# A change to a kernel

A Trainium2 kernel in raw Bass. Each change is traced through the code before it is run; then its result is given, and at the end why.

## The inputs

From the reference program:

~~~python
kernel_name = 'mk_gnn_preln_d2_gnn_r64_4edf25'
~~~

The reference program's inputs, by name, type and shape:

~~~text
x: float32 [100000, 64]
src: int32 [25000]
dst: int32 [25000]
edge_attr_32: float32 [25000, 32]
L0_gnn_W: float32 [64, 128]
L0_gnn_b: float32 [64]
L1_gnn_msg_w1: float32 [2, 96, 64]
L1_gnn_msg_b1: float32 [2, 64]
L1_gnn_msg_w2: float32 [2, 64, 64]
L1_gnn_msg_b2: float32 [2, 64]
L1_gnn_upd_w1: float32 [128, 64]
L1_gnn_upd_b1: float32 [64]
L1_gnn_upd_w2: float32 [64, 64]
L1_gnn_upd_b2: float32 [64]
~~~

## The kernel

This version passes the check below. Parts that the changes do not touch are left out, as marked.

~~~python
import concourse.bass as bass
from concourse import mybir
from collections import namedtuple
from contextlib import ExitStack
FP32 = mybir.dt.float32
I32 = mybir.dt.int32
BF16 = mybir.dt.bfloat16
ALU = mybir.AluOpType
ACT = mybir.ActivationFunctionType
AX = mybir.AxisListType
def gnn_program(nc, x, src, dst, edge_attr, gnn_w, gnn_b, msg_w1, msg_b1, msg_w2, msg_b2,
                upd_w1, upd_b1, upd_w2, upd_b2, out):
    N, D = x.shape
    E = src.shape[0]
    DE = edge_attr.shape[1]
    P = 128
    G = 16
    CHUNK = P * G
    NFULL = N // CHUNK
    STEPS = NFULL + 1
    PREST = (N - NFULL * CHUNK) // G
    assert PREST * G + NFULL * CHUNK == N
    Q = 4
    T = STEPS * Q
    assert (T - Q) * P < E <= T * P
    EPAD = T * P
    TF = E // P
    EREST = E - TF * P
    H = T // 2
    UNROLL = 4
    assert STEPS % UNROLL == 1
    GD = G * D
    QD = Q * D
    NBLK = GD // P
    R1 = D + 1
    EPS = 1e-5
    SENT = 1 << 17
    x1_d = nc.dram_tensor("x1_scratch", (N + EPAD, D), FP32, kind="Internal").ap()
    agg_d = nc.dram_tensor("agg_scratch", (N + EPAD, D), FP32, kind="Internal").ap()
    ctx = ExitStack()
    with ctx:
        def sb(name, shape, dt=FP32):
            return ctx.enter_context(nc.sbuf_tensor(name, shape, dt))
        def pb(name, cols):
            return ctx.enter_context(nc.psum_tensor(name, [P, cols], FP32))
        def sem(name):
            return ctx.enter_context(nc.semaphore(name))
        def sems(name, n):
            return [sem(f"{name}{k}") for k in range(n)]
        ident = sb("ident", [P, P])
        zeros = sb("zeros", [P, GD])
        ones = sb("ones", [1, P])
# ... lines 53 to 65 left out
        u1_bd = sb("u1_bd", [P, P])
        u2_bd = sb("u2_bd", [P, P])
        w1h = sb("w1h", [P, 2, P])
        w1e = sb("w1e", [P, Q, P])
# ... lines 70 to 72 left out
        w2u = sb("w2u", [P, D])
        b2c = sb("b2c", [D, 2])
        b2sum = sb("b2sum", [D, P])
        b2u = sb("b2u", [1, Q, D])
        b1c = sb("b1c", [P, 1])
        ub1c = sb("ub1c", [P, 1])
# ... lines 79 to 89 left out
        xin = [sb(f"xin{k}", [P, GD]) for k in range(UNROLL)]
        agg = [sb(f"agg{k}", [P, GD]) for k in range(2)]
        xc = [sb(f"xc{k}", [P, GD]) for k in range(2)]
        sq = sb("sq", [P, GD])
        h = [sb(f"h{k}", [P, GD]) for k in range(2)]
        hT = [sb(f"hT{k}", [P, GD]) for k in range(2)]
        xce = [sb(f"xce{k}", [P, QD]) for k in range(2)]
        sqe = sb("sqe", [P, QD])
        he = [sb(f"he{k}", [P, QD]) for k in range(2)]
        hTe = [sb(f"hTe{k}", [P, QD]) for k in range(2)]
        stats = sb("stats", [P, 3, G + Q])
        stat = stats[:, :, 0:G]
        state = stats[:, :, G:G + Q]
        eps = sb("eps", [P, 1])
        cols = [sb(f"cols{k}", [P, Q, 2]) for k in range(2)]
        same = [sb(f"same{k}", [P, Q, 2, P]) for k in range(2)]
        msg = [sb(f"msg{k}", [P, Q, R1]) for k in range(2)]
        run = [sb(f"run{k}", [P, Q, R1]) for k in range(2)]
        rdeg = sb("rdeg", [P, 2 * Q])
        ea = [sb(f"ea{k}", [P, Q * DE]) for k in range(UNROLL)]
        eaT = [sb(f"eaT{k}", [P, P]) for k in range(2)]
        hid = [sb(f"hid{k}", [P, Q * P]) for k in range(2)]
        psD = pb("psD", 512)
        psT = [pb(f"psT{k}", 512) for k in range(2)]
        psY = pb("psY", 1024)
        psE = pb("psE", 512)
        psR = pb("psR", 512)
        psH = pb("psH", 512)
        def wait(eng, s, value):
            if not isinstance(value, int) or value > 0:
                eng.wait_ge(s, value)
        def real(i):
            return not isinstance(i, int) or 0 <= i < STEPS
        def steps(eng, body, peel=2):
            turns = STEPS // UNROLL
            for u in range(UNROLL):
                body(u, 0, u)
            with eng.Fori(1, turns + 1 - peel) as k:
                for u in range(UNROLL):
                    body(k * UNROLL + u, k, u)
            for k in range(turns + 1 - peel, turns):
                for u in range(UNROLL):
                    body(k * UNROLL + u, k, u)
            body(STEPS - 1, turns, 0)
        FILLED_ROWS = 3
        psP = [psD, psH]
        w_loaded = sem("w_loaded")
# ... lines 137 to 156 left out
        a_stored = sems("a_stored", UNROLL)
        a_scat = sems("a_scat", UNROLL)
        b_x = sems("b_x", UNROLL)
        b_agg = sems("b_agg", 2)
        b_gath = sems("b_gath", UNROLL)
        b_ea = sems("b_ea", UNROLL)
        b_scat = sems("b_scat", UNROLL)
        b_stored = sems("b_stored", UNROLL)
        def stage(prefix, names):
            return namedtuple(prefix, names)(*(sem(f"{prefix}_{n}") for n in names))
        LN = ["sum", "xc", "sq", "ss", "std", "rstd", "h"]
        SEG = ["cols", "dstb", "same", "msg", "run_pe", "run", "deg", "rdeg", "rows"]
        ad = stage("ad", LN + ["tr0", "tr1", "hT0", "hT1", "y0", "y1", "x1_0", "x1"])
        ae = stage("ae", LN + SEG + ["tr", "hT", "w"])
        bd = stage("bd", LN + ["tr0", "tr1", "hT0", "hT1", "p0", "p1", "r0", "r1", "y0", "y1", "out"])
        be = stage("be", LN + SEG + ["tr", "hT", "eatr", "eaT", "hid_pe", "hid", "w"])
        fills = [(zeros, 0.0), (w_raw, 0.0), (u1_bd, 0.0), (u2_bd, 0.0), (w1h, 0.0), (w1e, 0.0), (ones, 1.0), (eps, EPS), (ones3, 1.0)]
        FILLED_ALL = FILLED_ROWS + len(fills)
        RUN_FILLED = 3
        W_DMAS = 2 * (2 + 2 + 2 + 2) + 2 * Q + 3
        SPARE_DMAS = -(-(EPAD // P) // G)
        block = ctx.enter_context(nc.Block())
        def node_chunk(t, i):
            return t[bass.ds(i * CHUNK, CHUNK), :].rearrange("(p g) d -> p (g d)", p=P)
        def node_rest(t):
            return t[NFULL * CHUNK:N, :].rearrange("(p g) d -> p (g d)", p=PREST)
        @block.sync
        def _(sp):
# ... lines 185 to 205 left out
            for a in range(2):
                lo = a * D
                for half in range(2):
                    sp.dma_start(w_raw[lo:lo + D, half, lo:lo + D], gnn_w[:, half * D:(half + 1) * D]
                                 ).then_inc(w_loaded, 16)
                sp.dma_start(u1_bd[lo:lo + D, lo:lo + D], upd_w1[0:D, :]).then_inc(w_loaded, 16)
                sp.dma_start(u2_bd[lo:lo + D, lo:lo + D], upd_w2[:, :]).then_inc(w_loaded, 16)
                for layer in range(2):
                    sp.dma_start(w1h[lo:lo + D, a, layer * D:(layer + 1) * D], msg_w1[layer, 0:D, :]
                                 ).then_inc(w_loaded, 16)
                sp.dma_start(ub1c[lo:lo + D, :], upd_b1.rearrange("(f o) -> f o", o=1)).then_inc(w_loaded, 16)
                sp.dma_start(b2c[:, a:a + 1], msg_b2[a, :].rearrange("(f o) -> f o", o=1)
                             ).then_inc(w_loaded, 16)
# ... lines 219 to 223 left out
            sp.dma_start(u1b[:, :], upd_w1[D:2 * D, :]).then_inc(w_loaded, 16)
            sp.dma_start(b1c[:, :], msg_b1.rearrange("l (f o) -> (l f) o", o=1)).then_inc(w_loaded, 16)
            def load_x(t, i, k, u, landed):
                if isinstance(i, int) and i == STEPS - 1:
                    sp.dma_start(xin[u][0:PREST, :], node_rest(t)).then_inc(landed[u], 16)
                else:
                    sp.dma_start(xin[u][:, :], node_chunk(t, i)).then_inc(landed[u], 16)
            def store_x(t, i, u, stored):
                if isinstance(i, int) and i == STEPS - 1:
                    sp.dma_start(node_rest(t), xin[u][0:PREST, :]).then_inc(stored[u], 16)
                else:
                    sp.dma_start(node_chunk(t, i), xin[u][:, :]).then_inc(stored[u], 16)
            load_x(x, 0, 0, 0, a_x)
            load_x(x, 1, 0, 1, a_x)
            load_x(x, 2, 0, 2, a_x)
# ... lines 239 to 244 left out
            def step_a(i, k, u):
                v = (u + 3) % UNROLL
                kv = k + (u + 3) // UNROLL
                if real(i - 1):
                    sp.wait_ge(a_stored[v], kv * 16)
                    sp.sem_inc(x1_landed, 1)
                if real(i + 3):
                    load_x(x, i + 3, kv, v, a_x)
                if isinstance(i, int) and i == STEPS - 1:
                    sp.dma_start(node_rest(agg_d), zeros[0:PREST, :]).then_inc(agg_zeroed, 16)
                else:
                    sp.dma_start(node_chunk(agg_d, i), zeros[:, :]).then_inc(agg_zeroed, 16)
                sp.wait_ge(ad.x1, i + 1)
                store_x(x1_d, i, u, a_stored)
            steps(sp, step_a)
            sp.wait_ge(a_stored[(STEPS - 1) % UNROLL], 16 * ((STEPS - 1) // UNROLL + 1))
            sp.sem_inc(x1_landed, 1)
            for u in range(UNROLL):
                sp.wait_ge(a_scat[u], 16 * Q * ((STEPS - 1 - u) // UNROLL + 1))
            def step_ea(i, k, u):
                wait(sp, be.eatr, i - UNROLL + 1)
                if isinstance(i, int) and i == STEPS - 1:
                    e0 = i * Q * P
                    nf = TF - i * Q
                    sp.dma_start(ea[u][:, 0:nf * DE].rearrange("p (q c) -> p q c", c=DE),
                                 edge_attr[e0:e0 + nf * P, :].rearrange("(q p) c -> p q c", p=P)
                                 ).then_inc(b_ea[u], 16)
                    sp.dma_start(ea[u][0:EREST, nf * DE:(nf + 1) * DE], edge_attr[e0 + nf * P:E, :]
                                 ).then_inc(b_ea[u], 16)
                else:
                    sp.dma_start(ea[u][:, :].rearrange("p (q c) -> p q c", c=DE),
                                 edge_attr[bass.ds(i * (Q * P), Q * P), :].rearrange("(q p) c -> p q c", p=P)
                                 ).then_inc(b_ea[u], 16)
            steps(sp, step_ea)
            def load_agg(i, s):
                sp.wait_ge(agg_landed, sp.value_load(need[0:1, 1, bass.ds(i, 1)], min_val=1, max_val=STEPS))
                if isinstance(i, int) and i == STEPS - 1:
                    sp.dma_start(agg[s][0:PREST, :], node_rest(agg_d)).then_inc(b_agg[s], 16)
                else:
                    sp.dma_start(agg[s][:, :], node_chunk(agg_d, i)).then_inc(b_agg[s], 16)
            load_x(x1_d, 0, 0, 0, b_x)
            load_agg(0, 0)
            load_x(x1_d, 1, 0, 1, b_x)
            load_x(x1_d, 2, 0, 2, b_x)
            def step_b(i, k, u):
                v = (u + 3) % UNROLL
                kv = k + (u + 3) // UNROLL
                wait(sp, b_stored[v], kv * 16)
                if real(i + 3):
                    load_x(x1_d, i + 3, kv, v, b_x)
                if not (isinstance(i, int) and i + 1 >= STEPS):
                    wait(sp, bd.p1, i)
                    load_agg(i + 1 if not isinstance(i, int) or i + 1 < NFULL else STEPS - 1, (u + 1) % 2)
                sp.wait_ge(bd.out, i + 1)
                store_x(out, i, u, b_stored)
            steps(sp, step_b)
            for u in range(UNROLL):
                sp.wait_ge(b_stored[u], 16 * ((STEPS - 1 - u) // UNROLL + 1))
        def norm_sum(dve, s, i, xv, st):
            wait(dve, s.xc, i)
            nc.vector.tensor_reduce(st[:, 0, :], xv, AX.X, ALU.add).then_inc(s.sum, 1)
        def norm_center(dve, s, i, xv, st, centered):
            n = xv.shape[1]
            wait(dve, s.h, i - 1)
            dve.wait_ge(s.sum, i + 1)
            nc.vector.scalar_tensor_tensor(out=centered[:, :].rearrange("p (g d) -> p g d", d=D),
                                           in0=st[:, 0, :].unsqueeze(2).to_broadcast([P, n, D]), scalar=-1.0 / D,
                                           in1=xv, op0=ALU.mult, op1=ALU.add).then_inc(s.xc, 1)
        def norm_square(act, s, i, centered, squared):
            act.wait_ge(s.xc, i + 1)
            wait(act, s.ss, i)
            nc.scalar.activation(squared[:, :], centered[:, :], ACT.Square, scale=D ** -0.5).then_inc(s.sq, 1)
        def norm_var(dve, s, i, squared, st):
            dve.wait_ge(s.sq, i + 1)
            nc.vector.tensor_reduce(st[:, 1, :], squared[:, :].rearrange("p (g d) -> p g d", d=D), AX.X,
                                    ALU.add).then_inc(s.ss, 1)
        def norm_std(act, s, i, st):
            act.wait_ge(s.ss, i + 1)
            nc.scalar.activation(st[:, 1, :], st[:, 1, :], ACT.Sqrt, bias=eps[:, 0:1]).then_inc(s.std, 1)
        def norm_rstd(dve, s, i, st):
            dve.wait_ge(s.std, i + 1)
            nc.vector.reciprocal(st[:, 2, :], st[:, 1, :]).then_inc(s.rstd, 1)
        def norm_relu(dve, s, i, centered, st, to, done=None):
            n = st.shape[2]
            dve.wait_ge(s.rstd, i + 1)
            nc.vector.scalar_tensor_tensor(out=to[:, :].rearrange("p (g d) -> p g d", d=D),
                                           in0=centered[:, :].rearrange("p (g d) -> p g d", d=D), scalar=0.0,
                                           in1=st[:, 2, :].unsqueeze(2).to_broadcast([P, n, D]),
                                           op0=ALU.max, op1=ALU.mult).then_inc(done or s.h, 1)
        def transposes(to, of, n, done):
            for j in range(n):
                last = nc.tensor.transpose(to[:, j * P:(j + 1) * P], of[:, j * P:(j + 1) * P], ident[:, :])
            last.then_inc(done, 1)
        def dst_columns(i, b):
            return nc.vector.tensor_copy(cols[b][:, :, :], dst_pair[:, bass.ds(i * Q, Q), :])
        def dst_rows(pe, s, i, b):
            pe.wait_ge(s.cols, i + 1)
            wait(pe, s.same, i)
            for q in range(Q):
                last = nc.tensor.transpose(psD[:, q * P:(q + 1) * P], cols[b][:, q, 0:1].to_broadcast([P, P]),
                                           ident[:, :])
            last.then_inc(s.dstb, 1)
        def dst_compare(dve, s, i, b):
            dve.wait_ge(s.dstb, i + 1)
            wait(dve, s.run_pe, Q * (i - 1))
            nc.vector.tensor_tensor(
                same[b][:, :, :, :],
                psD[:, :].rearrange("p (q o e) -> p q o e", q=Q, o=1).to_broadcast([P, Q, 2, P]),
                cols[b][:, :, :].unsqueeze(3).to_broadcast([P, Q, 2, P]), ALU.is_equal).then_inc(s.same, 1)
        def dst_sums(pe, s, i, b, tiles=range(Q)):
            pe.wait_ge(s.same, i + 1)
            pe.wait_ge(s.msg, i + 1)
            for q in tiles:
                to = psR[:, q * R1:(q + 1) * R1]
                before = run[b][:, q - 1, :] if q else run[1 - b][:, Q - 1, :]
                wait(pe, s.run, i * Q + q)
                nc.tensor.matmul(to, same[b][:, q, 0, :], msg[b][:, q, :], start=True, stop=False)
                nc.tensor.matmul(to, same[b][:, q, 1, :], before, start=False, stop=True).then_inc(s.run_pe, 1)
        def dst_sums_out(act, s, i, b, tiles):
            wait(act, s.rows, i - 1)
            for q in tiles:
                act.wait_ge(s.run_pe, i * Q + q + 1)
                nc.scalar.copy(run[b][:, q, :], psR[:, q * R1:(q + 1) * R1]).then_inc(s.run, 1)
        def dst_rows_out(dve, s, i, b, op, by):
            dve.wait_ge(s.run, (i + 1) * Q)
            nc.vector.tensor_scalar(rdeg[:, 0:Q], run[b][:, :, D], by, None, op).then_inc(s.deg, 1)
            dve.wait_ge(s.deg, i + 1)
            nc.vector.reciprocal(rdeg[:, Q:2 * Q], rdeg[:, 0:Q]).then_inc(s.rdeg, 1)
            dve.wait_ge(s.rdeg, i + 1)
            nc.vector.tensor_tensor(edge_rows[:, bass.ds(i * QD, QD)].rearrange("p (q d) -> p q d", d=D),
                                    run[b][:, :, 0:D], rdeg[:, Q:2 * Q].unsqueeze(2).to_broadcast([P, Q, D]),
                                    ALU.mult).then_inc(s.rows, 1)
# ... lines 377 to 387 left out
            def gather(table, j, landed):
                wait(pool, landed[j % UNROLL], 16 * Q * (j // UNROLL))
                for t in range(j * Q, (j + 1) * Q):
                    nc.gpsimd.indirect_dma_start(
                        out=edge_rows[:, t * D:(t + 1) * D], out_offset=None, in_=table,
                        in_offset=bass.IndirectOffsetOnAxis(ap=src_idx[:, t:t + 1], axis=0)
                    ).then_inc(landed[j % UNROLL], 16)
            def scatter(table, j, landed, op):
                wait(pool, landed[j % UNROLL], 16 * Q * (j // UNROLL))
                for t in range(j * Q, (j + 1) * Q):
                    nc.gpsimd.indirect_dma_start(
                        out=table, out_offset=bass.IndirectOffsetOnAxis(ap=end_idx[:, t:t + 1], axis=0),
                        in_=edge_rows[:, t * D:(t + 1) * D], in_offset=None, compute_op=op
                    ).then_inc(landed[j % UNROLL], 16)
# ... lines 402 to 428 left out
        def _(dve):
# ... lines 430 to 485 left out
            dve.wait_ge(need_ready, 7)
            nc.vector.tensor_reduce(need_f[:, 1, :], less[:, :, :], AX.X, ALU.add).then_inc(need_ready, 1)
            dve.wait_ge(need_ready, 8)
            nc.vector.tensor_scalar(need[:, :, :], need_f[:, :, :], 1.0, None, ALU.max).then_inc(need_ready, 1)
            dve.wait_ge(w_loaded, 16 * W_DMAS)
            nc.vector.tensor_tensor(b2sum[:, :], b2c[:, 0:1].to_broadcast([D, P]), b2c[:, 1:2].to_broadcast([D, P]),
                                    ALU.add).then_inc(w_prep, 1)
            dve.wait_ge(w_pe, 1)
            nc.vector.tensor_copy(w_bd[:, :, :], psT[0][:, 0:2 * P].rearrange("p (a c) -> p a c", a=2)
                                  ).then_inc(w_prep, 1)
            nc.vector.tensor_copy(w2t[:, :], psT[1][0:D, 0:P]).then_inc(w_prep, 1)
            dve.wait_ge(w_pe, 2)
            nc.vector.tensor_copy(w2u[:, :], psY[:, 0:D]).then_inc(w_prep, 1)
            nc.vector.tensor_copy(b2u[:, :, :], psY[0:1, D:2 * D].unsqueeze(1).to_broadcast([1, Q, D])
                                  ).then_inc(w_prep, 1)
            def edge_view(i):
                return edge_rows[:, bass.ds(i * QD, QD)].rearrange("p (q d) -> p q d", d=D)
            def node_view(u):
                return xin[u][:, :].rearrange("p (g d) -> p g d", d=D)
            def sums_a(i, k, u):
                if real(i):
                    dve.wait_ge(a_x[u], 16 * (k + 1))
                    norm_sum(dve, ad, i, node_view(u), stat)
                    dve.wait_ge(a_gath[u], 16 * Q * (k + 1))
                    norm_sum(dve, ae, i, edge_view(i), state)
            def center_a(i, u):
                if real(i):
                    norm_center(dve, ad, i, node_view(u), stat, xc[u % 2])
                    norm_center(dve, ae, i, edge_view(i), state, xce[u % 2])
            def columns(s, i, b):
                if real(i):
                    dst_columns(i, b).then_inc(s.cols, 1)
            columns(ae, 0, 0)
            sums_a(0, 0, 0)
            center_a(0, 0)
            sums_a(1, 0, 1)
            def step_a(i, k, u):
# ... lines 523 to 528 left out
                norm_rstd(dve, ae, i, stats)
                wait(dve, ad.tr1, i - 1)
                norm_relu(dve, ae, i, xc[b], stat, h[b], ad.h)
                wait(dve, ae.tr, i - 1)
                norm_relu(dve, ae, i, xce[b], state, he[b])
                sums_a(i + 2, k + (u + 2) // UNROLL, (u + 2) % UNROLL)
# ... lines 535 to 538 left out
            dst_rows_out(dve, ae, STEPS - 1, 0, ALU.max, 1.0)
            def sums_be(i, k, u):
                if real(i):
                    dve.wait_ge(b_gath[u], 16 * Q * (k + 1))
                    norm_sum(dve, be, i, edge_view(i), state)
            def center_be(i, b):
                if real(i):
                    norm_center(dve, be, i, edge_view(i), state, xce[b])
            columns(be, 0, 0)
            sums_be(0, 0, 0)
            center_be(0, 0)
            sums_be(1, 0, 1)
            def step_be(i, k, u):
                b = u % 2
                norm_var(dve, be, i, sqe, state)
                center_be(i + 1, 1 - b)
                norm_rstd(dve, be, i, state)
                dst_compare(dve, be, i, b)
                columns(be, i + 1, 1 - b)
                wait(dve, be.tr, i - 1)
                norm_relu(dve, be, i, xce[b], state, he[b])
                sums_be(i + 2, k + (u + 2) // UNROLL, (u + 2) % UNROLL)
                if real(i - 2):
                    dst_rows_out(dve, be, i - 2, b, ALU.add, 1e-8)
            steps(dve, step_be)
            dst_rows_out(dve, be, STEPS - 2, 1, ALU.add, 1e-8)
            dst_rows_out(dve, be, STEPS - 1, 0, ALU.add, 1e-8)
            def sums_bd(i, k, u):
                if real(i):
                    dve.wait_ge(b_x[u], 16 * (k + 1))
                    norm_sum(dve, bd, i, node_view(u), stat)
            def center_bd(i, u):
                if real(i):
                    norm_center(dve, bd, i, node_view(u), stat, xc[u % 2])
            def finish_bd(i, u):
                if real(i):
                    dve.wait_ge(bd.y1, i + 1)
                    nc.vector.tensor_tensor(xin[u][:, :], psY[:, :], xin[u][:, :], ALU.add).then_inc(bd.out, 1)
            sums_bd(0, 0, 0)
            center_bd(0, 0)
            sums_bd(1, 0, 1)
            def step_bd(i, k, u):
                norm_var(dve, bd, i, sq, stat)
                center_bd(i + 1, (u + 1) % UNROLL)
                norm_rstd(dve, bd, i, stat)
                wait(dve, bd.tr1, i - 1)
                norm_relu(dve, bd, i, xc[u % 2], stat, h[u % 2])
                sums_bd(i + 2, k + (u + 2) // UNROLL, (u + 2) % UNROLL)
                finish_bd(i - 1, (u - 1) % UNROLL)
            steps(dve, step_bd)
            finish_bd(STEPS - 1, 0)
        @block.scalar
        def _(act):
            def node_square(s, i, b):
                if real(i):
                    norm_square(act, s, i, xc[b], sq)
            def edge_square(s, i, b):
                if real(i):
                    norm_square(act, s, i, xce[b], sqe)
            def transposed_out(s, i, b, half):
                act.wait_ge((s.tr0, s.tr1)[half], i + 1)
                nc.scalar.copy(hT[b][:, half * 512:(half + 1) * 512], psT[half][:, :]
                               ).then_inc((s.hT0, s.hT1)[half], 1)
            def x1_out(i, u, half):
                if real(i):
                    act.wait_ge((ad.y0, ad.y1)[half], i + 1)
                    nc.scalar.copy(xin[u][:, half * 512:(half + 1) * 512], psY[:, half * 512:(half + 1) * 512]
                                   ).then_inc((ad.x1_0, ad.x1)[half], 1)
            def msg_a(i, b):
                act.wait_ge(ae.w, i + 1)
                wait(act, ae.run_pe, Q * (i - 1))
                if isinstance(i, int) and i < 2:
                    act.wait_ge(run_filled, RUN_FILLED)
                nc.scalar.copy(msg[b][:, :, 0:D], psH[:, 0:QD].rearrange("p (q d) -> p q d", d=D)
                               ).then_inc(ae.msg, 1)
            node_square(ad, 0, 0)
            edge_square(ae, 0, 0)
            def step_a(i, k, u):
# ... lines 617 to 621 left out
                if real(i - 1):
# ... lines 623 to 625 left out
                    x1_out(i - 1, (u - 1) % UNROLL, 1)
                wait(act, ad.y1, i - 1)
                transposed_out(ad, i, b, 0)
                act.wait_ge(ae.tr, i + 1)
                wait(act, ae.w, i - 1)
                nc.scalar.copy(hTe[b][:, :], psE[:, 0:QD]).then_inc(ae.hT, 1)
                transposed_out(ad, i, b, 1)
                msg_a(i, b)
            steps(act, step_a)
            dst_sums_out(act, ae, STEPS - 1, 0, range(Q))
            for half in range(2):
                x1_out(STEPS - 1, 0, half)
            edge_square(be, 0, 0)
            def step_be(i, k, u):
                b = u % 2
                norm_std(act, be, i, state)
                edge_square(be, i + 1, 1 - b)
                if real(i - 1):
                    dst_sums_out(act, be, i - 1, 1 - b, range(Q))
                act.wait_ge(be.eatr, i + 1)
                wait(act, be.hid_pe, i - 1)
                nc.scalar.copy(hTe[b][:, :], psE[:, 0:QD]).then_inc(be.hT, 1)
                nc.scalar.copy(eaT[b][:, :], psE[:, QD:QD + P]).then_inc(be.eaT, 1)
                act.wait_ge(be.hid_pe, i + 1)
                wait(act, be.w, i - 1)
                nc.scalar.activation(hid[b][:, :], psH[:, :], ACT.Relu, bias=b1c[:, 0:1]).then_inc(be.hid, 1)
                act.wait_ge(be.w, i + 1)
                wait(act, be.run_pe, Q * (i - 1))
                nc.scalar.copy(msg[b][:, :, 0:D], psY[:, 0:QD].rearrange("p (q d) -> p q d", d=D)
                               ).then_inc(be.msg, 1)
            steps(act, step_be)
            dst_sums_out(act, be, STEPS - 1, 0, range(Q))
            node_square(bd, 0, 0)
            def step_bd(i, k, u):
                b = u % 2
                norm_std(act, bd, i, stat)
                node_square(bd, i + 1, 1 - b)
                wait(act, bd.p1, i - 1)
                for half in range(2):
                    transposed_out(bd, i, b, half)
                for half in range(2):
                    act.wait_ge((bd.p0, bd.p1)[half], i + 1)
                    wait(act, (bd.y0, bd.y1)[half], i)
                    nc.scalar.activation(hid[half][:, :], psP[half][:, :], ACT.Relu, bias=ub1c[:, 0:1]
                                         ).then_inc((bd.r0, bd.r1)[half], 1)
            steps(act, step_bd)
        @block.tensor
        def _(pe):
            pe.wait_ge(pool_const, 6)
            for k, to in enumerate((psH, psE, psR)):
                pe.wait_ge(rows_conv, k + 1)
                for a in range(2):
                    last = nc.tensor.transpose(to[:, a * H:(a + 1) * H], rows_f[k][:, a * P:(a + 1) * P],
                                               ident[0:H, 0:H])
                last.then_inc(idxT, 1)
            pe.wait_ge(w_loaded, 16 * W_DMAS)
            for half in range(2):
                nc.tensor.transpose(psT[0][:, half * P:(half + 1) * P], w_raw[:, half, :], ident[:, :])
            nc.tensor.transpose(psT[1][0:D, 0:P], w2[:, :], ident[:, :]).then_inc(w_pe, 1)
            pe.wait_ge(w_prep, 3)
            nc.tensor.matmul(psY[:, 0:D], w2t[:, :], u1b[:, :], start=True, stop=True)
            nc.tensor.matmul(psY[:, D:2 * D], b2sum[:, :], u1b[:, :], start=True, stop=True).then_inc(w_pe, 1)
            pe.wait_ge(w_prep, 5)
            pe.wait_ge(idx_ready, 2)
            def norm_transposes(s, i, b):
                pe.wait_ge(s.h, i + 1)
                for half in range(2):
                    wait(pe, (s.hT0, s.hT1)[half], i)
                    transposes(psT[half], h[b][:, half * 512:(half + 1) * 512], 4, (s.tr0, s.tr1)[half])
            def by_nodes(s, i, half, source, weights, bias, ready, done, read, add=None):
                to = psY[:, half * 512:(half + 1) * 512]
                wait(pe, read, i)
                nc.tensor.matmul(to, ones3[:, :], bias3[:, bias, :], start=True, stop=False)
                if add is not None:
                    nc.tensor.matmul(to, ident[:, :], add[:, half * 512:(half + 1) * 512], start=False, stop=False)
                pe.wait_ge(ready, i + 1)
                for j in range(4):
                    last = nc.tensor.matmul(to[:, j * P:(j + 1) * P], source[:, j * P:(j + 1) * P], weights,
                                            start=False, stop=j == 3)
                last.then_inc(done, 1)
            pe.wait_ge(bias_moved, 16 * 6)
            dst_rows(pe, ae, 0, 0)
            def step_a(i, k, u):
                b = u % 2
                norm_transposes(ad, i, b)
                pe.wait_ge(ae.h, i + 1)
                wait(pe, ae.hT, i)
                transposes(psE[:, 0:QD], he[b], 2, ae.tr)
                if real(i + 1):
                    dst_rows(pe, ae, i + 1, 1 - b)
                pe.wait_ge(ae.hT, i + 1)
                wait(pe, ae.msg, i)
                for j in range(2):
                    last = nc.tensor.matmul(psH[:, j * P:(j + 1) * P], hTe[b][:, j * P:(j + 1) * P],
                                            w_bd[:, 1, :], start=True, stop=True)
                last.then_inc(ae.w, 1)
                for half in range(2):
                    by_nodes(ad, i, half, hT[b][:, half * 512:(half + 1) * 512], w_bd[:, 0, :], 0,
                             (ad.hT0, ad.hT1)[half], (ad.y0, ad.y1)[half], (ad.x1_0, ad.x1)[half], xin[u])
                    dst_sums(pe, ae, i, b, range(2 * half, 2 * half + 2))
            steps(pe, step_a)
            dst_rows(pe, be, 0, 0)
            def step_be(i, k, u):
                b = u % 2
                pe.wait_ge(be.h, i + 1)
                wait(pe, be.eaT, i)
                transposes(psE[:, 0:QD], he[b], 2, be.tr)
                pe.wait_ge(b_ea[u], 16 * (k + 1) if not (isinstance(i, int) and i == STEPS - 1) else 16 * (k + 2))
                transposes(psE[:, QD:QD + P], ea[u], 1, be.eatr)
                if real(i + 1):
                    dst_rows(pe, be, i + 1, 1 - b)
                pe.wait_ge(be.hT, i + 1)
                wait(pe, be.hid, i)
                for a in range(2):
                    nc.tensor.matmul(psH[:, a * QD:(a + 1) * QD], w1h[:, a, :], hTe[b][:, :], start=a == 0,
                                     stop=False)
                pe.wait_ge(be.eaT, i + 1)
                for q in range(Q):
                    at = ((q % 2) * 2 + q // 2) * P
                    last = nc.tensor.matmul(psH[:, at:at + P], w1e[:, q, :], eaT[b][:, :], start=False,
                                            stop=q == Q - 1)
                last.then_inc(be.hid_pe, 1)
                wait(pe, be.msg, i)
                nc.tensor.matmul(psY[:, 0:QD], ones[0:1, :], b2u[0:1, :, :], start=True, stop=False)
                pe.wait_ge(be.hid, i + 1)
                for q in range(Q):
                    at = ((q % 2) * 2 + q // 2) * P
                    last = nc.tensor.matmul(psY[:, q * D:(q + 1) * D], hid[b][:, at:at + P], w2u[:, :],
                                            start=False, stop=q == Q - 1)
                last.then_inc(be.w, 1)
                dst_sums(pe, be, i, b)
            steps(pe, step_be)
            def step_bd(i, k, u):
                b = u % 2
                norm_transposes(bd, i, b)
                pe.wait_ge(b_agg[b], 16 * (k * 2 + u // 2 + 1))
                for half in range(2):
                    pe.wait_ge((bd.hT0, bd.hT1)[half], i + 1)
                    wait(pe, (bd.r0, bd.r1)[half], i)
                    nc.tensor.matmul(psP[half][:, :], u1_bd[:, :], hT[b][:, half * 512:(half + 1) * 512],
                                     start=True, stop=False)
                    for j in range(4):
                        at = half * 512 + j * P
                        last = nc.tensor.matmul(psP[half][:, j * P:(j + 1) * P], agg[b][:, at:at + P],
                                                ident[:, :], start=False, stop=j == 3)
                    last.then_inc((bd.p0, bd.p1)[half], 1)
                for half in range(2):
                    by_nodes(bd, i, half, hid[half], u2_bd[:, :], 1, (bd.r0, bd.r1)[half],
                             (bd.y0, bd.y1)[half], bd.out)
            steps(pe, step_bd)
_INS = ['x', 'src', 'dst', 'edge_attr_32', 'L0_gnn_W', 'L0_gnn_b', 'L1_gnn_msg_w1', 'L1_gnn_msg_b1',
        'L1_gnn_msg_w2', 'L1_gnn_msg_b2', 'L1_gnn_upd_w1', 'L1_gnn_upd_b1', 'L1_gnn_upd_w2', 'L1_gnn_upd_b2']
def kernel(**inputs):
    import numpy as _np
    import concourse.bacc as _bacc
    from concourse import mybir as _mybir
    from concourse.bass_utils import run_bass_kernel_spmd as _run
    nc = _bacc.Bacc("TRN2", target_bir_lowering=False, num_devices=1)
    arrays, args = {}, []
    for name in _INS:
        a = _np.ascontiguousarray(inputs[name])
        arrays[f"in_{name}"] = a
        args.append(nc.dram_tensor(f"in_{name}", a.shape, _mybir.dt.from_np(a.dtype), kind="ExternalInput").ap())
    shape = inputs['x'].shape
    args.append(nc.dram_tensor("out", shape, _mybir.dt.float32, kind="ExternalOutput").ap())
    gnn_program(nc, *args)
    r = _run(nc, [arrays], core_ids=[0])
    return r.results[0]["out"]
~~~

## The check

Each version is built for the chip and then run in the instruction-level simulator with its race detector on. The run must end, and the outputs must be finite and agree with the reference within bounds. A version can fail by a data race, a semaphore race, a deadlock, NaN or inf, wrong values, a read of memory that it has not written, or a refusal by the build. The simulator fills memory that was never written with NaN and refuses most reads of bytes that still belong to an earlier tile.

## Change 1, to the kernel above

~~~diff
--- before.py
+++ after.py
@@ -108,6 +108,7 @@
         rdeg = sb("rdeg", [P, 2 * Q])
         ea = [sb(f"ea{k}", [P, Q * DE]) for k in range(UNROLL)]
         eaT = [sb(f"eaT{k}", [P, P]) for k in range(2)]
+        res = [sb(f"res{k}", [P, GD]) for k in range(2)]
         hid = [sb(f"hid{k}", [P, Q * P]) for k in range(2)]
         psD = pb("psD", 512)
         psT = [pb(f"psT{k}", 512) for k in range(2)]
@@ -120,8 +121,10 @@
                 eng.wait_ge(s, value)
         def real(i):
             return not isinstance(i, int) or 0 <= i < STEPS
-        def steps(eng, body, peel=2):
+        def steps(eng, body, peel=2, lead=0, lag=0):
             turns = STEPS // UNROLL
+            for i in range(-lead, 0):
+                body(i, i // UNROLL, i % UNROLL)
             for u in range(UNROLL):
                 body(u, 0, u)
             with eng.Fori(1, turns + 1 - peel) as k:
@@ -130,7 +133,8 @@
             for k in range(turns + 1 - peel, turns):
                 for u in range(UNROLL):
                     body(k * UNROLL + u, k, u)
-            body(STEPS - 1, turns, 0)
+            for i in range(STEPS - 1, STEPS + lag):
+                body(i, i // UNROLL, i % UNROLL)
         FILLED_ROWS = 3
         psP = [psD, psH]
         w_loaded = sem("w_loaded")
@@ -168,7 +172,7 @@
         SEG = ["cols", "dstb", "same", "msg", "run_pe", "run", "deg", "rdeg", "rows"]
         ad = stage("ad", LN + ["tr0", "tr1", "hT0", "hT1", "y0", "y1", "x1_0", "x1"])
         ae = stage("ae", LN + SEG + ["tr", "hT", "w"])
-        bd = stage("bd", LN + ["tr0", "tr1", "hT0", "hT1", "p0", "p1", "r0", "r1", "y0", "y1", "out"])
+        bd = stage("bd", LN + ["tr0", "tr1", "hT0", "hT1", "p0", "p1", "r0", "r1", "y0", "y1", "out0", "out"])
         be = stage("be", LN + SEG + ["tr", "hT", "eatr", "eaT", "hid_pe", "hid", "w"])
         fills = [(zeros, 0.0), (w_raw, 0.0), (u1_bd, 0.0), (u2_bd, 0.0), (w1h, 0.0), (w1e, 0.0), (ones, 1.0), (eps, EPS), (ones3, 1.0)]
         FILLED_ALL = FILLED_ROWS + len(fills)
@@ -228,11 +232,11 @@
                     sp.dma_start(xin[u][0:PREST, :], node_rest(t)).then_inc(landed[u], 16)
                 else:
                     sp.dma_start(xin[u][:, :], node_chunk(t, i)).then_inc(landed[u], 16)
-            def store_x(t, i, u, stored):
+            def store_x(of, t, i, u, stored):
                 if isinstance(i, int) and i == STEPS - 1:
-                    sp.dma_start(node_rest(t), xin[u][0:PREST, :]).then_inc(stored[u], 16)
+                    sp.dma_start(node_rest(t), of[0:PREST, :]).then_inc(stored[u], 16)
                 else:
-                    sp.dma_start(node_chunk(t, i), xin[u][:, :]).then_inc(stored[u], 16)
+                    sp.dma_start(node_chunk(t, i), of[:, :]).then_inc(stored[u], 16)
             load_x(x, 0, 0, 0, a_x)
             load_x(x, 1, 0, 1, a_x)
             load_x(x, 2, 0, 2, a_x)
@@ -255,7 +259,7 @@
                 else:
                     sp.dma_start(node_chunk(agg_d, i), zeros[:, :]).then_inc(agg_zeroed, 16)
                 sp.wait_ge(ad.x1, i + 1)
-                store_x(x1_d, i, u, a_stored)
+                store_x(xin[u], x1_d, i, u, a_stored)
             steps(sp, step_a)
             sp.wait_ge(a_stored[(STEPS - 1) % UNROLL], 16 * ((STEPS - 1) // UNROLL + 1))
             sp.sem_inc(x1_landed, 1)
@@ -282,22 +286,19 @@
                     sp.dma_start(agg[s][0:PREST, :], node_rest(agg_d)).then_inc(b_agg[s], 16)
                 else:
                     sp.dma_start(agg[s][:, :], node_chunk(agg_d, i)).then_inc(b_agg[s], 16)
-            load_x(x1_d, 0, 0, 0, b_x)
-            load_agg(0, 0)
-            load_x(x1_d, 1, 0, 1, b_x)
-            load_x(x1_d, 2, 0, 2, b_x)
+            for i in range(3):
+                load_x(x1_d, i, 0, i, b_x)
             def step_b(i, k, u):
-                v = (u + 3) % UNROLL
-                kv = k + (u + 3) // UNROLL
-                wait(sp, b_stored[v], kv * 16)
+                if real(i + 1):
+                    wait(sp, bd.p1, i)
+                    load_agg(i + 1, (u + 1) % 2)
+                if real(i - 1):
+                    sp.wait_ge(bd.out, i)
                 if real(i + 3):
-                    load_x(x1_d, i + 3, kv, v, b_x)
-                if not (isinstance(i, int) and i + 1 >= STEPS):
-                    wait(sp, bd.p1, i)
-                    load_agg(i + 1 if not isinstance(i, int) or i + 1 < NFULL else STEPS - 1, (u + 1) % 2)
-                sp.wait_ge(bd.out, i + 1)
-                store_x(out, i, u, b_stored)
-            steps(sp, step_b)
+                    load_x(x1_d, i + 3, k + (u + 3) // UNROLL, (u + 3) % UNROLL, b_x)
+                if real(i - 1):
+                    store_x(res[(u + 1) % 2], out, i - 1, (u - 1) % UNROLL, b_stored)
+            steps(sp, step_b, lead=1, lag=1)
             for u in range(UNROLL):
                 sp.wait_ge(b_stored[u], 16 * ((STEPS - 1 - u) // UNROLL + 1))
         def norm_sum(dve, s, i, xv, st):
@@ -514,6 +515,7 @@
                     norm_center(dve, ae, i, edge_view(i), state, xce[u % 2])
             def columns(s, i, b):
                 if real(i):
+                    wait(dve, s.same, i - 1)
                     dst_columns(i, b).then_inc(s.cols, 1)
             columns(ae, 0, 0)
             sums_a(0, 0, 0)
@@ -544,25 +546,22 @@
             def center_be(i, b):
                 if real(i):
                     norm_center(dve, be, i, edge_view(i), state, xce[b])
-            columns(be, 0, 0)
-            sums_be(0, 0, 0)
-            center_be(0, 0)
-            sums_be(1, 0, 1)
             def step_be(i, k, u):
                 b = u % 2
-                norm_var(dve, be, i, sqe, state)
-                center_be(i + 1, 1 - b)
-                norm_rstd(dve, be, i, state)
-                dst_compare(dve, be, i, b)
-                columns(be, i + 1, 1 - b)
-                wait(dve, be.tr, i - 1)
-                norm_relu(dve, be, i, xce[b], state, he[b])
-                sums_be(i + 2, k + (u + 2) // UNROLL, (u + 2) % UNROLL)
-                if real(i - 2):
-                    dst_rows_out(dve, be, i - 2, b, ALU.add, 1e-8)
-            steps(dve, step_be)
-            dst_rows_out(dve, be, STEPS - 2, 1, ALU.add, 1e-8)
-            dst_rows_out(dve, be, STEPS - 1, 0, ALU.add, 1e-8)
+                columns(be, i, b)
+                if real(i + 1):
+                    norm_var(dve, be, i + 1, sqe, state)
+                center_be(i + 2, b)
+                if real(i - 1):
+                    dst_compare(dve, be, i - 1, 1 - b)
+                if real(i + 1):
+                    norm_rstd(dve, be, i + 1, state)
+                    wait(dve, be.tr, i)
+                    norm_relu(dve, be, i + 1, xce[1 - b], state, he[1 - b])
+                sums_be(i + 3, k + (u + 3) // UNROLL, (u + 3) % UNROLL)
+                if real(i - 3):
+                    dst_rows_out(dve, be, i - 3, 1 - b, ALU.add, 1e-8)
+            steps(dve, step_be, lead=3, lag=3)
             def sums_bd(i, k, u):
                 if real(i):
                     dve.wait_ge(b_x[u], 16 * (k + 1))
@@ -570,23 +569,26 @@
             def center_bd(i, u):
                 if real(i):
                     norm_center(dve, bd, i, node_view(u), stat, xc[u % 2])
-            def finish_bd(i, u):
-                if real(i):
-                    dve.wait_ge(bd.y1, i + 1)
-                    nc.vector.tensor_tensor(xin[u][:, :], psY[:, :], xin[u][:, :], ALU.add).then_inc(bd.out, 1)
-            sums_bd(0, 0, 0)
-            center_bd(0, 0)
-            sums_bd(1, 0, 1)
+            def finish_bd(i, u, half):
+                if real(i):
+                    cols_of = slice(half * 512, (half + 1) * 512)
+                    dve.wait_ge((bd.y0, bd.y1)[half], i + 1)
+                    nc.vector.tensor_tensor(res[u % 2][:, cols_of], psY[:, cols_of], xin[u][:, cols_of], ALU.add
+                                            ).then_inc((bd.out0, bd.out)[half], 1)
             def step_bd(i, k, u):
-                norm_var(dve, bd, i, sq, stat)
                 center_bd(i + 1, (u + 1) % UNROLL)
-                norm_rstd(dve, bd, i, stat)
-                wait(dve, bd.tr1, i - 1)
-                norm_relu(dve, bd, i, xc[u % 2], stat, h[u % 2])
+                if real(i - 1):
+                    wait(dve, b_stored[(u + 1) % UNROLL], 16 * (k + (u - 3) // UNROLL + 1))
+                finish_bd(i - 1, (u - 1) % UNROLL, 0)
+                if real(i + 1):
+                    norm_var(dve, bd, i + 1, sq, stat)
+                finish_bd(i - 1, (u - 1) % UNROLL, 1)
+                if real(i + 1):
+                    norm_rstd(dve, bd, i + 1, stat)
+                    wait(dve, bd.tr1, i)
+                    norm_relu(dve, bd, i + 1, xc[(u + 1) % 2], stat, h[(u + 1) % 2])
                 sums_bd(i + 2, k + (u + 2) // UNROLL, (u + 2) % UNROLL)
-                finish_bd(i - 1, (u - 1) % UNROLL)
-            steps(dve, step_bd)
-            finish_bd(STEPS - 1, 0)
+            steps(dve, step_bd, lead=2, lag=1)
         @block.scalar
         def _(act):
             def node_square(s, i, b):
@@ -635,40 +637,49 @@
             dst_sums_out(act, ae, STEPS - 1, 0, range(Q))
             for half in range(2):
                 x1_out(STEPS - 1, 0, half)
-            edge_square(be, 0, 0)
             def step_be(i, k, u):
                 b = u % 2
-                norm_std(act, be, i, state)
-                edge_square(be, i + 1, 1 - b)
-                if real(i - 1):
-                    dst_sums_out(act, be, i - 1, 1 - b, range(Q))
-                act.wait_ge(be.eatr, i + 1)
-                wait(act, be.hid_pe, i - 1)
-                nc.scalar.copy(hTe[b][:, :], psE[:, 0:QD]).then_inc(be.hT, 1)
-                nc.scalar.copy(eaT[b][:, :], psE[:, QD:QD + P]).then_inc(be.eaT, 1)
-                act.wait_ge(be.hid_pe, i + 1)
-                wait(act, be.w, i - 1)
-                nc.scalar.activation(hid[b][:, :], psH[:, :], ACT.Relu, bias=b1c[:, 0:1]).then_inc(be.hid, 1)
-                act.wait_ge(be.w, i + 1)
-                wait(act, be.run_pe, Q * (i - 1))
-                nc.scalar.copy(msg[b][:, :, 0:D], psY[:, 0:QD].rearrange("p (q d) -> p q d", d=D)
-                               ).then_inc(be.msg, 1)
-            steps(act, step_be)
-            dst_sums_out(act, be, STEPS - 1, 0, range(Q))
-            node_square(bd, 0, 0)
+                if real(i + 1):
+                    norm_std(act, be, i + 1, state)
+                if real(i):
+                    act.wait_ge(be.eatr, i + 1)
+                    wait(act, be.hid_pe, i - 1)
+                    nc.scalar.copy(hTe[b][:, :], psE[:, 0:QD]).then_inc(be.hT, 1)
+                    nc.scalar.copy(eaT[b][:, :], psE[:, QD:QD + P]).then_inc(be.eaT, 1)
+                if real(i - 2):
+                    dst_sums_out(act, be, i - 2, b, range(0, 1))
+                edge_square(be, i + 2, b)
+                if real(i - 1):
+                    act.wait_ge(be.hid_pe, i)
+                    wait(act, be.w, i - 2)
+                    nc.scalar.activation(hid[1 - b][:, :], psH[:, :], ACT.Relu, bias=b1c[:, 0:1]
+                                         ).then_inc(be.hid, 1)
+                if real(i - 2):
+                    dst_sums_out(act, be, i - 2, b, range(1, 3))
+                if real(i - 1):
+                    act.wait_ge(be.w, i)
+                    wait(act, be.run_pe, Q * (i - 2))
+                    nc.scalar.copy(msg[1 - b][:, :, 0:D], psY[:, 0:QD].rearrange("p (q d) -> p q d", d=D)
+                                   ).then_inc(be.msg, 1)
+                if real(i - 2):
+                    dst_sums_out(act, be, i - 2, b, range(3, 4))
+            steps(act, step_be, lead=2, lag=2)
             def step_bd(i, k, u):
                 b = u % 2
-                norm_std(act, bd, i, stat)
+                if real(i):
+                    wait(act, bd.p1, i - 1)
+                    for half in range(2):
+                        transposed_out(bd, i, b, half)
                 node_square(bd, i + 1, 1 - b)
-                wait(act, bd.p1, i - 1)
-                for half in range(2):
-                    transposed_out(bd, i, b, half)
-                for half in range(2):
-                    act.wait_ge((bd.p0, bd.p1)[half], i + 1)
-                    wait(act, (bd.y0, bd.y1)[half], i)
-                    nc.scalar.activation(hid[half][:, :], psP[half][:, :], ACT.Relu, bias=ub1c[:, 0:1]
-                                         ).then_inc((bd.r0, bd.r1)[half], 1)
-            steps(act, step_bd)
+                if real(i + 1):
+                    norm_std(act, bd, i + 1, stat)
+                if real(i):
+                    for half in range(2):
+                        act.wait_ge((bd.p0, bd.p1)[half], i + 1)
+                        wait(act, (bd.y0, bd.y1)[half], i)
+                        nc.scalar.activation(hid[half][:, :], psP[half][:, :], ACT.Relu, bias=ub1c[:, 0:1]
+                                             ).then_inc((bd.r0, bd.r1)[half], 1)
+            steps(act, step_bd, lead=1)
         @block.tensor
         def _(pe):
             pe.wait_ge(pool_const, 6)
@@ -724,55 +735,67 @@
                              (ad.hT0, ad.hT1)[half], (ad.y0, ad.y1)[half], (ad.x1_0, ad.x1)[half], xin[u])
                     dst_sums(pe, ae, i, b, range(2 * half, 2 * half + 2))
             steps(pe, step_a)
-            dst_rows(pe, be, 0, 0)
             def step_be(i, k, u):
                 b = u % 2
-                pe.wait_ge(be.h, i + 1)
-                wait(pe, be.eaT, i)
-                transposes(psE[:, 0:QD], he[b], 2, be.tr)
-                pe.wait_ge(b_ea[u], 16 * (k + 1) if not (isinstance(i, int) and i == STEPS - 1) else 16 * (k + 2))
-                transposes(psE[:, QD:QD + P], ea[u], 1, be.eatr)
-                if real(i + 1):
-                    dst_rows(pe, be, i + 1, 1 - b)
-                pe.wait_ge(be.hT, i + 1)
-                wait(pe, be.hid, i)
-                for a in range(2):
-                    nc.tensor.matmul(psH[:, a * QD:(a + 1) * QD], w1h[:, a, :], hTe[b][:, :], start=a == 0,
-                                     stop=False)
-                pe.wait_ge(be.eaT, i + 1)
-                for q in range(Q):
-                    at = ((q % 2) * 2 + q // 2) * P
-                    last = nc.tensor.matmul(psH[:, at:at + P], w1e[:, q, :], eaT[b][:, :], start=False,
-                                            stop=q == Q - 1)
-                last.then_inc(be.hid_pe, 1)
-                wait(pe, be.msg, i)
-                nc.tensor.matmul(psY[:, 0:QD], ones[0:1, :], b2u[0:1, :, :], start=True, stop=False)
-                pe.wait_ge(be.hid, i + 1)
-                for q in range(Q):
-                    at = ((q % 2) * 2 + q // 2) * P
-                    last = nc.tensor.matmul(psY[:, q * D:(q + 1) * D], hid[b][:, at:at + P], w2u[:, :],
-                                            start=False, stop=q == Q - 1)
-                last.then_inc(be.w, 1)
-                dst_sums(pe, be, i, b)
-            steps(pe, step_be)
+                if real(i):
+                    pe.wait_ge(be.h, i + 1)
+                    wait(pe, be.eaT, i)
+                    transposes(psE[:, 0:QD], he[b], 2, be.tr)
+                    pe.wait_ge(b_ea[u], 16 * (k + (2 if isinstance(i, int) and i == STEPS - 1 else 1)))
+                    transposes(psE[:, QD:QD + P], ea[u], 1, be.eatr)
+                if real(i - 2):
+                    dst_sums(pe, be, i - 2, b, range(0, 1))
+                if real(i - 1):
+                    pe.wait_ge(be.hT, i)
+                    wait(pe, be.hid, i - 1)
+                    for a in range(2):
+                        nc.tensor.matmul(psH[:, a * QD:(a + 1) * QD], w1h[:, a, :], hTe[1 - b][:, :], start=a == 0,
+                                         stop=False)
+                    pe.wait_ge(be.eaT, i)
+                    for q in range(Q):
+                        at = ((q % 2) * 2 + q // 2) * P
+                        last = nc.tensor.matmul(psH[:, at:at + P], w1e[:, q, :], eaT[1 - b][:, :], start=False,
+                                                stop=q == Q - 1)
+                    last.then_inc(be.hid_pe, 1)
+                if real(i - 2):
+                    dst_sums(pe, be, i - 2, b, range(1, 2))
+                if real(i):
+                    dst_rows(pe, be, i, b)
+                if real(i - 2):
+                    dst_sums(pe, be, i - 2, b, range(2, 3))
+                if real(i - 1):
+                    wait(pe, be.msg, i - 1)
+                    nc.tensor.matmul(psY[:, 0:QD], ones[0:1, :], b2u[0:1, :, :], start=True, stop=False)
+                    pe.wait_ge(be.hid, i)
+                    for q in range(Q):
+                        at = ((q % 2) * 2 + q // 2) * P
+                        last = nc.tensor.matmul(psY[:, q * D:(q + 1) * D], hid[1 - b][:, at:at + P], w2u[:, :],
+                                                start=False, stop=q == Q - 1)
+                    last.then_inc(be.w, 1)
+                if real(i - 2):
+                    dst_sums(pe, be, i - 2, b, range(3, 4))
+            steps(pe, step_be, lag=2)
             def step_bd(i, k, u):
                 b = u % 2
-                norm_transposes(bd, i, b)
-                pe.wait_ge(b_agg[b], 16 * (k * 2 + u // 2 + 1))
-                for half in range(2):
-                    pe.wait_ge((bd.hT0, bd.hT1)[half], i + 1)
-                    wait(pe, (bd.r0, bd.r1)[half], i)
-                    nc.tensor.matmul(psP[half][:, :], u1_bd[:, :], hT[b][:, half * 512:(half + 1) * 512],
-                                     start=True, stop=False)
-                    for j in range(4):
-                        at = half * 512 + j * P
-                        last = nc.tensor.matmul(psP[half][:, j * P:(j + 1) * P], agg[b][:, at:at + P],
-                                                ident[:, :], start=False, stop=j == 3)
-                    last.then_inc((bd.p0, bd.p1)[half], 1)
-                for half in range(2):
-                    by_nodes(bd, i, half, hid[half], u2_bd[:, :], 1, (bd.r0, bd.r1)[half],
-                             (bd.y0, bd.y1)[half], bd.out)
-            steps(pe, step_bd)
+                if real(i):
+                    norm_transposes(bd, i, b)
+                if real(i - 1):
+                    for half in range(2):
+                        by_nodes(bd, i - 1, half, hid[half], u2_bd[:, :], 1, (bd.r0, bd.r1)[half],
+                                 (bd.y0, bd.y1)[half], (bd.out0, bd.out)[half])
+                if real(i):
+                    pe.wait_ge(b_agg[b], 16 * (k * 2 + u // 2 + 1))
+                    for half in range(2):
+                        pe.wait_ge((bd.hT0, bd.hT1)[half], i + 1)
+                        wait(pe, (bd.r0, bd.r1)[half], i)
+                        nc.tensor.matmul(psP[half][:, :], u1_bd[:, :], hT[b][:, half * 512:(half + 1) * 512],
+                                         start=True, stop=False)
+                        for j in range(4):
+                            at = half * 512 + j * P
+                            last = nc.tensor.matmul(psP[half][:, j * P:(j + 1) * P], agg[b][:, at:at + P],
+                                                    ident[:, :], start=False, stop=j == 3)
+                        last.then_inc((bd.p0, bd.p1)[half], 1)
+            steps(pe, step_bd, lag=1)
 _INS = ['x', 'src', 'dst', 'edge_attr_32', 'L0_gnn_W', 'L0_gnn_b', 'L1_gnn_msg_w1', 'L1_gnn_msg_b1',
         'L1_gnn_msg_w2', 'L1_gnn_msg_b2', 'L1_gnn_upd_w1', 'L1_gnn_upd_b1', 'L1_gnn_upd_w2', 'L1_gnn_upd_b2']
 def kernel(**inputs):
~~~

### Trace

1. Hunks in order.
 - `res` adds two `[P, GD]` SBUF buffers.
 - `steps` gains `lead` and `lag`, running bodies at negative `i` and at `i >= STEPS`.
 - `bd` gains the semaphore `out0`.
 - `store_x` takes its source as an argument; phase A passes `xin[u]`.
 - `step_b` (SP) is reordered: agg load, wait on `bd.out`, x load, store of `res`. It is called with `lead=1, lag=1`, and its prologue is now `for i in range(3)`.
 - `columns` waits on `s.same`.
 - DVE `step_be` is shifted (`lead=3, lag=3`). DVE `step_bd` writes `res` in halves (`lead=2, lag=1`).
 - ACT `step_be` (`lead=2, lag=2`) and `step_bd` (`lead=1`) are shifted.
 - PE `step_be` (`lag=2`) and `step_bd` (`lag=1`) are shifted; `dst_sums` is split by tile.

2. `steps` for the unchanged phases. The final loop runs `range(STEPS-1, STEPS)`, giving `body(STEPS-1, turns, 0)` because `STEPS % 4 == 1`. This equals the old call. Phase A keeps its trip order; parts of its step_a are left out, and the diff does not touch them.

3. `res` takes 2 × 1024 × 4 = 8 KiB per partition with D = 64. Several buffer declarations are left out, so a total cannot be formed. DVE writes every column of `res` in two halves before SP stores it, since `store_x` follows `sp.wait_ge(bd.out, i)` and `bd.out` counts the second half. The first half's completion needs a line: `out0` has no wait on SP. Both halves are DVE instructions, and the second half starts only after the first by the strict FIFO; the Trainium skill's DRAIN note in "VectorE: DVE Perf Modes" says that flush is not a visibility fence. Between the halves sits `norm_var(i + 1)`, and PE's read of `out0` is separate. This is a lesser question; at the tail (`i = STEPS`) the halves are adjacent.

4. DVE `step_be`, first trips. At `i=-3`, k=-1 and u=1, so `sums_be(0, 0, 0)`. At `i=-2`, `center_be(0, 0)` and `sums_be(1, 0, 1)`. At `i=-1`, `norm_var(0)`, `center_be(1, 1)`, `norm_relu` from `xce[0]` to `he[0]`, `sums_be(2, 0, 2)`. At `i=0`, `columns(0)`, then variance 1. Slots agree with the old code.

5. Can the edge pipeline deadlock? PE step i needs `be.h >= i+1`, made in DVE step i-1. `dst_rows(i)` needs `same >= i`, made by `dst_compare(i-1)` in DVE step i, before which DVE needs `sq` for i+1, made by ACT in step i-1 at `edge_square(be, i + 2, b)`. DVE relu(i+1) waits `be.tr >= i`, made in PE step i-1. `dst_rows_out(i-3)` waits for `run` of i-3, finished in ACT step i-1. Every arrow goes back or forward within one step without a loop.

6. PSUM reuse from the edge phase to the node phase. The first write of `psY` in the last phase is the bias matmul of `by_nodes(0)`; its `read` wait is 0. PE had already waited `s.msg >= STEPS` in `dst_sums(STEPS-1)`, so the ACT copy from `psY` is over. `psD` is covered by `s.same >= STEPS`, `psH` by `be.hid >= STEPS`.

7. PE and DVE in `step_bd`, middle trip i. `by_nodes(i-1, half)` waits `(bd.out0, bd.out)[half] >= i-1`, the read of the same `psY` half by DVE in step i-1. `ready >= i` comes from ACT in step i-1. `finish_bd(i-1)` waits `y0/y1 >= i`. Its `res[(i-1)%2]` was last used by chunk i-3, and the wait on `b_stored[(u+1)%4]` for `16*(k+(u-3)//4+1)` counts exactly that store. No loop here.

8. SP `step_b`, first trip. `lead=1` calls `body(-1, -1, 3)`.
 - `real(0)`: `load_agg(0, 0)` waits on `agg_landed`, then loads `agg[0]`.
 - `real(-2)` is false, so there is no `bd.out` wait.
 - `real(i + 3)` = `real(2)` is true: `load_x(x1_d, 2, -1 + 6 // 4 = 0, 6 % 4 = 2, b_x)`.
 Has chunk 2 been loaded already? `for i in range(3): load_x(x1_d, i, 0, i, b_x)` loads chunks 0, 1 and 2. So chunk 2 goes into `xin[2]` twice, each with `.then_inc(b_x[2], 16)`.

9. Does anything order the two DMAs? Between them SP waits only on `agg_landed` (`bd.p1` at value -1 is skipped). That wait concerns scatters into `agg_d`, and no printed line ties it to `b_x[2]`. The Trainium skill's "DMA: Bandwidth & Descriptors" says two DMAs through the same queue are not ordered, since a later descriptor guarantees earlier reads but not writes. The two writes of `xin[2]` are therefore unordered.

10. What follows on DVE. `sums_bd(2, 0, 2)` at i=0 waits `b_x[2] >= 16`, which the first load alone can meet, or a mixture of both. It then reads `xin[2]` while the second load may be writing: a second conflict, and also a wait that different increments can meet. Chunk 6 (i+3 at i=3, u=3, kv=1) waits for 32, a count already reached by the two loads of chunk 2, so the read of `xin[2]` for chunk 6 is not ordered after its own DMA. From there slot 2 is one load ahead for the rest of the run.

11. Is the overlap harmless because the bytes are equal? For chunk 2 they are equal, but ordering is what the detector tests. For chunk 6 and later the contents differ.

12. Remaining places. At `lag`, i = STEPS: u=1, `store_x(res[0], out, STEPS-1, 0)`; chunk STEPS-1 is even, so `res[0]` is right. `load_x(i+3)` for i >= 1 follows `bd.out >= i`, the last read of that slot. `load_agg(i+1)` waits `bd.p1 >= i`, freeing `agg[(i+1)%2]`. The added `wait(dve, s.same, i - 1)` refers to a compare issued earlier on the same queue, so it closes.

13. Weighing. The certain fault, present on every schedule, is the duplicate load of chunk 2. It is met first as two unordered DMA writes to `xin[2]`, before the counts of `b_x[2]` mislead a reader. The same lines also make `b_x[2]` ambiguous, so a semaphore-race report is the close alternative; wrong values would come only if the run got past both. The forecast is a data race on `xin[2]`.

Verdict before the run: it fails with a data race (chance of passing: 4 in 100).

### Result

The version failed with a data race.

~~~text
RaceCondition: Single-core race (core 0)
WRITE(xin2) without proper synchronization with prior op WRITE(xin2) that updates b_x2 to 16, but this WRITE only waited on b_x2 >= 0. Both are SDMA packets (numbered per (queue, engine) ring, over the whole run, in the order their producers registered them): prior is packets on HWDGE queue of SP (qSPDynamicHW) engines 0,1,2,3,4,5,6,7,8,9,10,11,12,13,14,15 (#256 on engine 0); current is packets on HWDGE queue of SP (qSPDynamicHW) engines 0,1,2,3,4,5,6,7,8,9,10,11,12,13,14,15 (#258 on engine 0): same ring (engine 0), but no packet from #256 up to (not including) #258 carries DMB or WB, and a bi [cut]
Prior Instruction I-333 :  SP DMACopy out=[dt.float32@xin2_set:[[1024, 128], [1, 1024]]] in=[dt.float32@x1_scratch_set+262144:[[1024, 128], [1, 1024]]] queue=qSPDynamicHW mode=Copy oob_is_err=True cce_op=AluOpType.bypass single_packet=False ant_dge_precooked=True  update:S[b_x2]+=16
Current Instruction I-345 :  SP DMACopy out=[dt.float32@xin2_set:[[1024, 128], [1, 1024]]] in=[dt.float32@x1_scratch_set+262144:[[1024, 128], [1, 1024]]] queue=qSPDynamicHW mode=Copy oob_is_err=True cce_op=AluOpType.bypass single_packet=False ant_dge_precooked=True  update:S[b_x2]+=16
~~~

## Trying a fix

Step 8 already found this fault. Prior `I-333` is the prologue's chunk-2 load, current `I-345` the load of `body(-1, -1, 3)`; both write `xin2` and raise `b_x2`. The prior update to 16 meets a wait of 0. The message is cut. The prologue must stop after chunk 1.

~~~diff
--- before.py
+++ after.py
@@ -287,5 +287,5 @@
                 else:
                     sp.dma_start(agg[s][:, :], node_chunk(agg_d, i)).then_inc(b_agg[s], 16)
-            for i in range(3):
+            for i in range(2):
                 load_x(x1_d, i, 0, i, b_x)
             def step_b(i, k, u):
~~~

Chunks 0 and 1 come from the prologue, chunk 2 from `i = -1`, and each later one from step `i` once `bd.out` has reached `i`, so every `b_x` slot counts one load per chunk. Chunk 2 now starts after the wait on `agg_landed`, which needs no node step. The risk is a fault further on in the node phase, such as the two halves of `res` stored after a wait on `bd.out` alone; phase A stores `xin` the same way after `ad.x1`. Chance of passing: 90 in 100.

The patched version passed the check.

The pass confirms that one load per chunk suffices and shows no second fault in the node phase, `res` halves included; the patched version was not run on a chip. It cures the fault, adds no order, and gives up no part of the change: the surplus load alone goes. That the `agg_landed` wait "needs no node step" rests on left-out lines, where that semaphore is raised. No other printed prologue keeps a load that a lead trip repeats.

## Why change 1 failed

The deciding rule is in the message and in the Trainium skill's DMA page: sharing a ring does not order a write after an earlier write. Before the change `step_b` had no negative trip, so its first load was chunk 3, and the prologue alone loaded chunks 0 to 2.

A chip is exposed too: the two writes of chunk 2 carry equal bytes, but with its count met early, `sums_bd` can read `xin[2]` before chunk 6 has landed, depending on timing.

The trace in hindsight. Step 8 decided it, by running the lead trip with numbers; step 9 named the missing order, and the message confirms both. The counts of steps 8 and 10 hold: slot 2, turn 0, chunk 6 at 32.

The second fault named in step 10, the ambiguous `b_x[2]`, is absent from the patched version, since each chunk raises it once.

The pass also shows that the simulator finds no deadlock in the shifted pipelines of steps 5 and 7 and no race in the `res` halves that step 3 left open; it says nothing of the chip there. Step 12's closing of the added `columns` wait rests, for the `ae` phase, on left-out lines of `step_a`.

To carry over. When a software pipeline's prologue moves into lead trips of the loop body, run each negative trip with numbers and check that every chunk is loaded once, against the prologue lines that remain. A duplicate load races with its twin unless something orders it after the first one's completion, such as a wait on it. Where it raises the same semaphore it also puts that slot's count one load ahead of the later waits, even when the two loads are ordered.
